# A change to a kernel

A Trainium2 kernel in Tile. Each change is traced through the code before it is run; then its result is given, and at the end why.

## The reference

~~~python
import numpy as np
import jax
import jax.numpy as jnp
def _softmax(x, axis=-1):
    return jax.nn.softmax(x, axis=axis)
def _gelu(x):
    return jax.nn.gelu(x, approximate=True)
def _silu(x):
    return jax.nn.silu(x)
def _sigmoid(x):
    return jax.nn.sigmoid(x)
def _layernorm(x, axis=-1, eps=1e-5):
    m = jnp.mean(x, axis=axis, keepdims=True)
    v = jnp.var(x, axis=axis, keepdims=True)
    return (x - m) / jnp.sqrt(v + eps)
def _scatter_add(tgt, idx, src, axis=0):
    return tgt.at[idx].add(src)
def _segment_sum(src, seg, n):
    return jax.ops.segment_sum(src, seg, n)
kernel_name = 'mk_adj_ffn_d1_adj_256_a23c91'
def setup_inputs(seed: int = 0):
    np.random.seed(seed)
    _w = jnp.asarray
    def _rec_inputs():
        import jax
        import jax.numpy as jnp
        _gk = jax.random.key(seed)
        x = -0.000929 + 1 * jax.random.normal(jax.random.fold_in(_gk, 1), (4096, 256), jnp.float32)
        _w = (1.0 + jnp.arange(4096, dtype=jnp.float32)) ** -0.5
        _w = _w / _w.mean()
        _pij = jnp.clip(0.0078125 * _w[:, None] * _w[None, :], 0.0, 1.0)
        _a = jax.random.uniform(jax.random.fold_in(_gk, 2), (4096, 4096)) < _pij
        adj = _a.astype(jnp.int32)
        return x, adj
    x, adj = _rec_inputs()
    def _L0_gnn_setup():
        import jax, jax.numpy as jnp
        import numpy as np
        N, IN_DIM, OUT_DIM, HEADS = (4096, 256, 256, 4)
        HEAD_DIM = OUT_DIM // HEADS
        NEG_INF = -9000000000000000.0
        LN_EPS = 1e-05
        key = jax.random.key(seed)
        ks = jax.random.split(key, 8)
        x = jax.random.normal(ks[0], (N, IN_DIM), dtype=jnp.float32)
        adj = jax.random.randint(ks[1], (N, N), 0, 2, dtype=jnp.int32)
        W = jax.random.normal(ks[2], (HEADS, IN_DIM, HEAD_DIM), dtype=jnp.float32) * (1.0 / np.sqrt(IN_DIM))
        a1 = jax.random.normal(ks[3], (HEADS, HEAD_DIM), dtype=jnp.float32) * (1.0 / np.sqrt(2 * HEAD_DIM))
        a2 = jax.random.normal(ks[4], (HEADS, HEAD_DIM), dtype=jnp.float32) * (1.0 / np.sqrt(2 * HEAD_DIM))
        Wr = jax.random.normal(ks[5], (IN_DIM, OUT_DIM), dtype=jnp.float32) * (1.0 / np.sqrt(IN_DIM))
        br = jax.random.normal(ks[6], (OUT_DIM,), dtype=jnp.float32) * 0.01
        gamma = jnp.ones((OUT_DIM,), dtype=jnp.float32)
        beta = jnp.zeros((OUT_DIM,), dtype=jnp.float32)
        return {'x': x, 'adj': adj, 'W': W, 'a1': a1, 'a2': a2, 'Wr': Wr, 'br': br, 'gamma': gamma, 'beta': beta}
    _L0_gnn_all = _L0_gnn_setup()
    _L0_gnn_in = {k: v for k, v in _L0_gnn_all.items() if k in ('W', 'a1', 'a2', 'Wr', 'br', 'gamma', 'beta', )}
    del _L0_gnn_all
    def _L0_ffn_setup():
        import jax, jax.numpy as jnp
        import numpy as np
        TOP_K = 2
        key = jax.random.key(seed)
        ks = jax.random.split(key, 4)
        B, L, D, H, E = (8, 4096, 256, 1024, 8)
        s = 0.02
        return {'x': jax.random.normal(ks[0], (B, L, D), jnp.float32), 'Wg': jax.random.normal(ks[1], (D, E), jnp.float32) * s, 'bg': jnp.zeros((E,), jnp.float32), 'W1': jax.random.normal(ks[2], (E, D, H), jnp.float32) * s, 'b1': jnp.zeros((E, H), jnp.float32), 'W2': jax.random.normal(ks[3], (E, H, D), jnp.float32) * s, 'b2': jnp.zeros((E, D), jnp.float32)}
    _L0_ffn_all = _L0_ffn_setup()
    _L0_ffn_in = {k: v for k, v in _L0_ffn_all.items() if k in ('Wg', 'bg', 'W1', 'b1', 'W2', 'b2', )}
    del _L0_ffn_all
    return {
        "x": x,
        "adj": adj,
        "L0_gnn_W": _L0_gnn_in["W"],
        "L0_gnn_a1": _L0_gnn_in["a1"],
        "L0_gnn_a2": _L0_gnn_in["a2"],
        "L0_gnn_Wr": _L0_gnn_in["Wr"],
        "L0_gnn_br": _L0_gnn_in["br"],
        "L0_gnn_gamma": _L0_gnn_in["gamma"],
        "L0_gnn_beta": _L0_gnn_in["beta"],
        "L0_ffn_Wg": _L0_ffn_in["Wg"],
        "L0_ffn_bg": _L0_ffn_in["bg"],
        "L0_ffn_W1": _L0_ffn_in["W1"],
        "L0_ffn_b1": _L0_ffn_in["b1"],
        "L0_ffn_W2": _L0_ffn_in["W2"],
        "L0_ffn_b2": _L0_ffn_in["b2"],
    }
def reference(x, adj, L0_gnn_W, L0_gnn_a1, L0_gnn_a2, L0_gnn_Wr, L0_gnn_br, L0_gnn_gamma, L0_gnn_beta, L0_ffn_Wg, L0_ffn_bg, L0_ffn_W1, L0_ffn_b1, L0_ffn_W2, L0_ffn_b2):
    import jax
    import jax.numpy as jnp
    def _L0_gnn_ref(x, adj, W, a1, a2, Wr, br, gamma, beta):
        import jax, jax.numpy as jnp
        import numpy as np
        N, IN_DIM, OUT_DIM, HEADS = (4096, 256, 256, 4)
        HEAD_DIM = OUT_DIM // HEADS
        NEG_INF = -9000000000000000.0
        LN_EPS = 1e-05
        h = jnp.einsum('nd,hdk->hnk', x, W)
        s_col = jnp.einsum('hnk,hk->hn', h, a1)
        s_row = jnp.einsum('hnk,hk->hn', h, a2)
        e = jax.nn.leaky_relu(s_row[:, :, None] + s_col[:, None, :], negative_slope=0.2)
        e = jnp.where(adj[None, :, :] > 0, e, NEG_INF)
        att = jax.nn.softmax(e, axis=-1)
        h_prime = jnp.einsum('hij,hjk->hik', att, h)
        out = jnp.transpose(h_prime, (1, 0, 2)).reshape(N, OUT_DIM)
        residual = x @ Wr + br
        y = jax.nn.elu(out) + residual
        mu = jnp.mean(y, axis=-1, keepdims=True)
        var = jnp.var(y, axis=-1, keepdims=True)
        return gamma * (y - mu) / jnp.sqrt(var + LN_EPS) + beta
    def _L0_ffn_ref(x, Wg, bg, W1, b1, W2, b2):
        import jax, jax.numpy as jnp
        import numpy as np
        TOP_K = 2
        B, L, D = x.shape
        E = W1.shape[0]
        xf = x.reshape(-1, D)
        gate_logits = xf @ Wg + bg
        top_w, top_i = jax.lax.top_k(gate_logits, TOP_K)
        top_w = jax.nn.softmax(top_w, axis=-1)
        w_dense = jnp.sum(jax.nn.one_hot(top_i, E, dtype=xf.dtype) * top_w[..., None], axis=1)
        out = jnp.zeros_like(xf)
        for e in range(E):
            h = jax.nn.gelu(xf @ W1[e] + b1[e], approximate=False)
            out = out + w_dense[:, e:e + 1] * (h @ W2[e] + b2[e])
        return out.reshape(B, L, D)
    x = x + _L0_gnn_ref(_layernorm(x, axis=-1), adj, L0_gnn_W, L0_gnn_a1, L0_gnn_a2, L0_gnn_Wr, L0_gnn_br, L0_gnn_gamma, L0_gnn_beta)
    x = x + _L0_ffn_ref((_layernorm(x, axis=-1))[None], L0_ffn_Wg, L0_ffn_bg, L0_ffn_W1, L0_ffn_b1, L0_ffn_W2, L0_ffn_b2)[0]
    return x
~~~

## The kernel

This version passes the check below. Parts that the changes do not touch are left out, as marked.

~~~python
from contextlib import ExitStack
from functools import partial
import concourse.bass as bass
import concourse.tile as tile
from concourse import bass_isa, mybir
from concourse._compat import with_exitstack
from concourse.bass import ts
from concourse.masks import make_identity
F32 = mybir.dt.float32
I32 = mybir.dt.int32
BF16 = mybir.dt.bfloat16
AF = mybir.ActivationFunctionType
OP = mybir.AluOpType
AX = mybir.AxisListType
PSUM = bass.MemoryType.PSUM
P = 128
EPS = 1e-5
SLOPE = 0.2
# ... lines 19 to 21 left out
CH = P
TT = 2 * CH
WT = 3 * CH
WARM = 37
LIST = 36 * CH
# ... lines 27 to 49 left out
):
    nc = tc.nc
    N, D = x.shape
    H, _, K = W.shape
    E, _, F = W1.shape
    NT = N // P
    DC = D // P
    FC = F // P
    B = 512
    NB = N // B
    HB = 2
    R = HB * B
    NR = N // R
    EARLY = -(-(2 * (N - R) - E * (TT - 1)) // TT)
# ... lines 64 to 66 left out
    LAG = 6
    W_1, W_2, ID, FIRST, RW = D, D + 1, D + 2, D + 3, D + 4
    TB = B // P
    HK = H * K
    Q = 32
    const = ctx.enter_context(tc.tile_pool(name="const", bufs=1))
    small = ctx.enter_context(tc.tile_pool(name="small", bufs=3))
    ident = const.tile([P, P], F32)
    make_identity(nc, ident)
    made = nc.cur_bb.bb.instructions[-1]
    lists = nc.dram_tensor("lists", [E * LIST, RW], F32, kind="Internal").ap()
    parts = nc.dram_tensor("parts", [NB, H, B], F32, kind="Internal").ap()
    residual = nc.dram_tensor("residual", [N, D], F32, kind="Internal").ap()
# ... lines 80 to 95 left out
    before = const.tile([P, P], BF16)
# ... lines 97 to 104 left out
        nc.vector.tensor_scalar(before, ahead, 0.0, None, op0=OP.is_gt)
# ... lines 106 to 109 left out
    def rstd_of(var, n, part=1.0):
        v = small.tile([P, n], F32, tag="v", name="v")
        nc.vector.tensor_scalar(v, var, part, EPS, op0=OP.mult, op1=OP.add)
# ... lines 113 to 122 left out
    def root_of(var, n, part=1.0, steps=3):
        v = small.tile([P, n], F32, tag="v", name="v")
        nc.vector.tensor_scalar(v, var, part, EPS, op0=OP.mult, op1=OP.add)
# ... lines 126 to 130 left out
        for _ in range(steps):
# ... lines 132 to 135 left out
    def moments(src):
        mv = small.tile([P, TB, 2], F32, tag="mv", name="mv")
# ... lines 138 to 142 left out
    def sums_of(name):
        return small.tile([P, TB], F32, tag=name, name=name)
    def spread(src, total, junk):
        off = sums_of("off")
# ... lines 147 to 154 left out
    moe = ctx.enter_context(tc.tile_pool(name="moe", bufs=1))
    fin = ctx.enter_context(tc.tile_pool(name="fin", bufs=1))
    ps = ctx.enter_context(tc.tile_pool(name="ps", bufs=1, space=PSUM))
    gam = fin.tile([P, D], F32)
    bet = fin.tile([P, D], F32)
    hbar = fin.tile([P, H // 2], F32)
    home = [fin]
    def large(name):
        return home[0].tile([P, TB, D], F32, tag="large", name=name, bufs=3)
    def first_large(name):
        return fin.tile([P, TB, D], F32, tag="first", name=name, bufs=2)
    def loaded(name):
        return fin.tile([P, TB, D], F32, tag="loaded", name=name, bufs=2)
    def residuals(name):
        return fin.tile([P, TB, D], F32, tag="residual", name=name, bufs=1)
    def bank(shape, name):
        return ps.tile(shape, F32, tag="bank", name=name, bufs=3)
    tiny = fin.tile([P, 1], F32)
    nc.vector.memset(tiny, TINY)
    xr0 = moe.tile([CH, 2, RW], F32)
    w10 = moe.tile([P, DC, F], F32)
    b1r = moe.tile([E * FC, P], F32)
# ... lines 177 to 183 stand in the diff
        return plans[0].tile(shape, dtype, name=name, bufs=1)
    def tables(tag, width):
        return {
            "expert": moe_tile(f"expert{tag}", [P, width]),
            "mark": moe_tile(f"mark{tag}", [P, width]),
            "own": moe_tile(f"own{tag}", [P, width, E]),
            "place": moe_tile(f"place{tag}", [P, width]),
            "rows": moe_tile(f"rows{tag}", [P, width]),
# ... lines 192 to 194 left out
            "parts": 3 if tag == "w" else 2,
            "upto": moe_tile(f"upto{tag}", [P, E]),
        }
    def whole(name, n, least):
        more = moe_tile(f"more{name}", [P, E, KT])
        less = moe_tile(f"less{name}", [P, E])
        nc.vector.tensor_scalar(less, n, least, None, op0=OP.subtract)
        nc.vector.tensor_tensor(
            more, less.unsqueeze(2).to_broadcast([P, E, KT]),
# ... lines 204 to 235 left out
            nc.vector.tensor_reduce(t["rows"], past, AX.X, OP.add)
            nc.vector.tensor_tensor(place, place, t["rows"], OP.add)
        nc.vector.tensor_scalar(place, place, float(TT), None, op0=OP.mult)
        nc.vector.tensor_tensor(past, own, n.unsqueeze(1).to_broadcast(wide), OP.mult)
        nc.vector.tensor_reduce(t["rows"], past, AX.X, OP.add)
        nc.vector.tensor_tensor(t["rows"], t["rows"], place, OP.subtract)
# ... lines 242 to 263 left out
    def plan_rest():
# ... lines 265 to 295 left out
            spare = moe_tile(f"spare{name}", [CH, width, t["parts"]])
# ... lines 297 to 315 left out
        for e in range(E):
            end = nc.values_load(
                ends[0:1, e : e + 1], engines=[mybir.EngineType.Pool],
                min_val=e * LIST, max_val=e * LIST + N,
                skip_runtime_bounds_check_because="a list holds each token at most once",
# ... lines 321 to 325 left out
    def after(ins, other, reason):
        tc.add_manual_dep(
            ins, other.name,
# ... lines 329 to 332 left out
    def queue(ins):
        if last[0] is not None:
            tc.add_manual_dep(
                ins.ins, last[0],
                mybir.DependencyInfo(
                    mybir.DependencyClass.NoSync, mybir.DependencyReason.DATA
                ),
# ... lines 340 to 349 stand in the diff
            t["int"][0:1, row, i : i + 1], engines=[mybir.EngineType.SP],
            min_val=0, max_val=top, skip_runtime_bounds_check_because=why,
        )
    def load_rows_of(t, i, xr):
        rows = t["parts"] * CH
        first = entry(t, 1, i, E * LIST - WT)
        ins = nc.sync.dma_start(
            xr, lists[bass.ds(first, rows), :].rearrange("(c p) d -> p c d", p=CH)
        ).ins
        for i in listed:
            after(ins, i, "rows of the tile")
    def load_blocks_of(t, i, xb, known):
        first = entry(t, 1, i, E * LIST - WT)
        rows = lists[bass.ds(first, t["parts"] * CH), :]
        begun = [nc.sync.dma_start(known, rows[:, D:].rearrange("(c p) d -> p c d", p=CH))]
        for c in range(DC):
# ... lines 366 to 370 left out
        for ins in begun:
# ... lines 372 to 376 left out
    with ExitStack() as layer:
        gat = layer.enter_context(tc.tile_pool(name="gat", bufs=1))
        wall = gat.tile([P, DC, HK + 2 * H], F32)
        wr = gat.tile([P, DC, D], F32)
        brm = gat.tile([P, D], F32)
        ab = large("ab").rearrange("p t d -> p (t d)")[:, : 2 * HK]
        ab = ab.rearrange("p (s k) -> p s k", s=2)
        nc.scalar.dma_start(ab[:, 0], over_partitions(a1, HK))
        nc.scalar.dma_start(ab[:, 1], over_partitions(a2, HK))
        for c in range(DC):
            nc.scalar.dma_start(
                wall[:, c, :HK].rearrange("p (h k) -> p h k", h=H),
                W[:, ts(c, P), :].rearrange("h p k -> p h k"),
            )
        nc.scalar.dma_start(wr, Wr.rearrange("(c p) d -> p c d", p=P))
        nc.scalar.dma_start(brm, over_partitions(br, D))
        def rest_of_loads():
            nc.gpsimd.dma_start(wg[:, :, :E], Wg.rearrange("(c p) e -> p c e", p=P))
            nc.gpsimd.dma_start(bgb, over_partitions(bg, E))
            nc.gpsimd.dma_start(gam, over_partitions(gamma, D))
            nc.gpsimd.dma_start(bet, over_partitions(beta, D))
# ... lines 398 to 404 stand in the diff
                pr = large("wa").rearrange("p t d -> p (t d)")[:, : 2 * HK]
                pr = pr.rearrange("p (s k) -> p s k", s=2)
                nc.vector.tensor_tensor(
                    pr, wall[:, c : c + 1, :HK].to_broadcast([P, 2, HK]), ab, OP.mult
                )
                nc.vector.tensor_reduce(
                    wall[:, c, HK:], pr.rearrange("p s (h k) -> p (s h) k", h=H), AX.X, OP.add
                )
            sq = gat.tile([P, DC, H], F32)
            nc.vector.tensor_tensor(sq, wall[:, :, HK : HK + H], wall[:, :, HK : HK + H], OP.mult)
            pl = bank([P, H], "plim")
            for c in range(DC):
# ... lines 417 to 422 stand in the diff
                flag, wide, 0.5 * SPREAD, None, op0=OP.is_gt
            ).ins
        er0 = gat.tile([P, HB, H, B], F32)
        er1 = gat.tile([P, HB, H, B], F32)
        first_masks = er1[:, 0].rearrange("p h r -> p (h r)").bitcast(BF16)
        first_masks = first_masks.rearrange("p (t r) -> p t r", t=TB)
        first_adj = er1[:, 1].rearrange("p h r -> p (h r)").bitcast(I32)
        first_adj = first_adj.rearrange("p (t r) -> p t r", t=2)
        ha = gat.tile([P, NT, HK], F32)
        unit = gat.tile([P, NT, H, HB + 1], F32)
        nc.gpsimd.memset(unit, 0.0)
        sums = gat.tile([P, DC, NB], F32)
        eb = gat.tile([P, NT, H], F32)
        acc = [
            [
                ps.tile([P, B], F32, tag=f"acc{half}{i}", name=f"acc{half}{i}")
                for i in range(H // 2)
            ]
            for half in range(HB)
        ]
        den = ps.tile([P, B], F32, tag="den")
        nc.vector.memset(den, 0.0)
        turned = {}
        def warm_up(n):
            idle = acc[1][1]
            for i in range(n):
                nc.tensor.matmul(
                    idle, all1, all1[:, :1].to_broadcast([P, B]), start=(i == 0), stop=(i == n - 1)
                )
        def rows_loaded(b):
            xb = loaded("xb")
            if b == 0:
                for t in range(TB):
                    nc.sync.dma_start(xb[:, t, :], x[ts(t, P), :])
            else:
                nc.sync.dma_start(xb, rows_of(x, b))
            return xb
        def measured(b, xb=None):
            if xb is None:
# ... lines 462 to 494 stand in the diff
                marks[f"turned{b}"] = nc.scalar.activation(
# ... lines 496 to 502 stand in the diff
            here = slice(b * TB, (b + 1) * TB)
# ... lines 504 to 545 stand in the diff
            if apart:
                nc.scalar.activation(eb[:, here, :], cols, AF.Exp, scale=1.0 - SLOPE)
                nc.vector.tensor_scalar(turn, rows, 0.0, None, op0=OP.max)
                nc.scalar.activation(part, part, AF.Exp, scale=SLOPE - 1.0)
# ... lines 550 to 555 stand in the diff
            cols, rows = sc[:, :, :H], sc[:, :, H:]
            phs = [acc[t // 2][t % 2][:, : HK + 2 * H] for t in range(TB)]
            for t in range(TB):
                for c in range(DC):
                    nc.tensor.matmul(
# ... lines 561 to 570 stand in the diff
            )
            nc.scalar.activation(part, part, AF.Exp, scale=SLOPE - 1.0)
            store_parts(0, part, nc.sync)
            ed = unit[:, :TB, :, 1]
            nc.scalar.activation(ed, cols, AF.Exp, scale=SLOPE)
            nc.scalar.activation(eb[:, :TB, :], cols, AF.Exp, scale=1.0 - SLOPE)
        def factor_first():
            ed = unit[:, :TB, :, 1]
            phs = [acc[t // 2][t % 2][:, : HK + 2 * H] for t in range(TB)]
            for t in range(TB):
                marks["h"] = nc.vector.tensor_tensor(
                    ha[:, t, :].rearrange("p (h k) -> p h k", h=H),
                    phs[t][:, :HK].rearrange("p (h k) -> p h k", h=H),
                    ed[:, t].unsqueeze(2).to_broadcast([P, H, K]), OP.mult,
                ).ins
        def residual_first():
            rb = residuals("rb")
            for t in range(0, TB, 2):
                pr = bank([P, 2, D], "pr")
                for k in range(2):
                    for c in range(DC):
                        nc.tensor.matmul(
                            pr[:, k, :], turned[0][:, c, ts(t + k, P)], wr[:, c, :],
                            start=(c == 0), stop=(c == DC - 1),
                        )
                nc.vector.tensor_tensor(
                    rb[:, t : t + 2, :], pr, brm.unsqueeze(1).to_broadcast([P, 2, D]), OP.add
                )
# ... lines 599 to 605 stand in the diff
                parts[b].rearrange("h (t p) -> h t p", p=P),
                sp,
            )
        def load_rows(er, b, n, queue_of):
            queue_of.dma_start(
                er.rearrange("p s h r -> p (s h r)"), over_partitions(parts[b], n * H * B)
            )
        def mean_of_h():
            xm = small.tile([P, DC], F32, tag="xm", name="xm", bufs=1)
            nc.vector.tensor_reduce(xm, sums, AX.X, OP.add)
            nc.vector.tensor_scalar(xm, xm, 1.0 / N, None, op0=OP.mult)
# ... lines 617 to 626 stand in the diff
            nc.sync.dma_start(
                at,
                adjT[j * P : (j + n) * P, rows.start : rows.stop].rearrange(
                    "(t p) i -> p t i", p=P
                ),
            )
            return at
        def rows_of_head(w, j, half, h):
            for g in range(K // Q):
                here = h % 2 * K + g * Q
                queue(nc.tensor.matmul(
                    acc[half][h // 2][here : here + Q, :],
                    ha[:, j, h * K + g * Q : h * K + (g + 1) * Q], w[half][h],
                    start=(j == 0), stop=(j == NT - 1),
                ))
        def weights_of_head(w, j, half, h):
            here = PLACE[h] * Q
            queue(nc.tensor.matmul(
                den[here : here + HB, :], unit[:, j, h, 1 - half : 1 - half + HB], w[half][h],
# ... lines 646 to 662 stand in the diff
                nc.vector.reciprocal(z[:, :, h : h + 2], pd[:, :, PLACE[h] : PLACE[h] + 2, :HB])
            return z
        def list_rows(xe, y, total, junk):
            off, square = spread(y, total, junk)
            yield
            r = rstd_of(square, TB, 1.0 / D)
            nc.vector.tensor_tensor(off, off, r, OP.mult)
            for t in range(TB):
                nc.scalar.activation(
                    xe[:, t, :D], y[:, t, :], AF.Identity,
                    bias=off[:, t : t + 1], scale=r[:, t : t + 1],
                )
            yield
        def route_rows(b, xe):
            n = xe.shape[1]
            turned_rows = []
            if not ordered[0]:
                yield
            for g in range(0, n, TB):
                xT = large("xT").rearrange("p t d -> p (t d)")
                turned_rows.append(xT.rearrange("p (c i) -> p c i", c=DC))
                for c in range(DC):
                    pt = bank([P, B], "ptx")
# ... lines 686 to 719 left out
            for k in range(2):
# ... lines 721 to 726 left out
                f = small.tile([P, n], F32, tag="first", name="first")
                nc.vector.tensor_reduce(f, o, AX.X, OP.max)
                nc.vector.tensor_tensor(
                    o, o, f.unsqueeze(2).to_broadcast(full), OP.is_equal
# ... lines 731 to 737 left out
            nc.vector.tensor_tensor(d, m[:, 1, :], m[:, 0, :], OP.subtract)
            th = small.tile([P, n], F32, tag="th", name="th")
            nc.scalar.activation(th, d, AF.Tanh, scale=0.5)
# ... lines 741 to 743 left out
            nc.vector.tensor_scalar(xe[:, :, W_2], th, 0.5, 0.5, op0=OP.mult, op1=OP.add)
            nc.vector.scalar_tensor_tensor(
                xe[:, :, ID], p1, 0.0, token[:, b * TB : b * TB + n], op0=OP.mult, op1=OP.add
            )
            yield
# ... lines 749 to 754 stand in the diff
                order_of(nc.tensor.matmul(
                    pk[:, t + 1 :, :], all1,
                    on[:, t : t + 1, :].to_broadcast([P, n - t, E]),
                    start=False, stop=(t == n - 1),
                ))
            if not ordered[0]:
                yield
            rank = small.tile(full, F32, tag="rank", name="rank", bufs=2)
            nc.vector.tensor_tensor(
                rank, pk[:, :n], filled.unsqueeze(1).to_broadcast(full), OP.add
            )
            nc.vector.tensor_tensor(filled, filled, pk[:, n], OP.add)
            nc.vector.tensor_tensor(
                oh, oh, rank.unsqueeze(1).to_broadcast([P, 2, n, E]), OP.mult
# ... lines 769 to 771 left out
            at = small.tile([P, 2, n], I32, tag="at", name="at")
            nc.vector.tensor_copy(at, pos)
            if b == 0:
                missed = small.tile([P, 2, E], F32, tag="missed", name="missed", bufs=1)
                nc.vector.tensor_tensor(
                    missed, rank[:, :2], starts.unsqueeze(1).to_broadcast([P, 2, E]),
                    OP.subtract,
# ... lines 779 to 782 left out
                nc.vector.tensor_tensor(
                    missed, token[:, :2].unsqueeze(2).to_broadcast([P, 2, E]), missed,
                    OP.subtract,
                )
                po = bank([CH, E], "po")
                hit = home[0].tile([P, 2, E, CH], BF16, tag="large", name="hit", bufs=3)
                for t in range(2):
                    nc.vector.tensor_tensor(
                        hit[:, t], across.unsqueeze(1).to_broadcast([P, E, CH]),
                        missed[:, t].unsqueeze(2).to_broadcast([P, E, CH]), OP.is_equal,
                    )
# ... lines 794 to 803 stand in the diff
                for k in range(2):
                    ins = nc.gpsimd.indirect_dma_start(
                        lists, bass.IndirectOffsetOnAxis(ap=at[:, k, t : t + 1], axis=0),
                        xe[:, t, :], None,
                    ).ins
                    for i in listed:
                        tc.declare_no_dep(ins, i.name, reason="other places of the lists")
                    listed.append(ins)
# ... lines 812 to 831 stand in the diff
                    a * HB + half, u[:, half], z[:, :, :, half], xe[:, ts(half, TB)]
                )
            yield from route_rows(a * HB, xe)
        def rows_listed():
            return fin.tile([P, HB * TB, RW], F32, tag="xe", name="xe", bufs=1)
        def finish_block(b, u, z, xe):
            xb = loaded("xf")
            nc.scalar.copy(xb, bet.unsqueeze(1).to_broadcast([P, TB, D]))
            nc.gpsimd.dma_start(xb, rows_of(x, b), accum_op=OP.add)
# ... lines 841 to 854 stand in the diff
                    yield
            m = large("m")
            nc.scalar.activation(m, y, AF.Relu, scale=-1.0)
            nc.scalar.activation(m, m, AF.Exp, scale=-1.0)
            yield
            nc.vector.scalar_tensor_tensor(y, y, 0.0, m, op0=OP.max, op1=OP.add)
            total = sums_of("total")
            for t in range(TB):
                nc.vector.scalar_tensor_tensor(
                    y[:, t, :], y[:, t, :], 0.0, rb[:, t, :], op0=OP.add, op1=OP.add,
                    accum_out=total[:, t : t + 1],
                )
            off, square = spread(y, total, m)
            yield
            r = rstd_of(square, TB, 1.0 / D)
            for t in range(TB):
                nc.vector.scalar_tensor_tensor(
                    y[:, t, :], y[:, t, :], off[:, t : t + 1], gam, op0=OP.add, op1=OP.mult
# ... lines 873 to 882 left out
        def loads_of(b, room):
            xb, rb = loaded("xf"), room("rb")
# ... lines 885 to 887 left out
        def sums_out():
            u = fin.tile([P, HB, H // 2, B], F32, tag="u", name="u", bufs=1)
            ud = fin.tile([P, B], F32, tag="ud", name="ud", bufs=1)
# ... lines 891 to 907 left out
        def last_block(b, u, z, given, xe):
            xb, rb = given
            y = large("y")
            for t in range(0, TB, 2):
                pt = bank([P, 2, HK], "ptr")
# ... lines 913 to 926 left out
            ins = nc.vector.tensor_tensor(y, y, rb, OP.add).ins
# ... lines 928 to 931 left out
            mv = moments(y)
# ... lines 933 to 936 left out
            r, _ = root_of(mv[:, :, 1], TB)
# ... lines 938 to 943 left out
            mv = moments(y)
            r, _ = root_of(mv[:, :, 1], TB)
# ... lines 946 to 960 left out
        def load_mask(a, j):
            at = load_adj(gat, range(a * R, (a + 1) * R), j, 1, 3)
            am = gat.tile([P, R], BF16, tag="am", name="am", bufs=3)
            mask_of(at[:, 0], am)
            return am
        def mask_of(at, am):
            nc.scalar.activation(am, at, AF.Relu, scale=2.0)
# ... lines 968 to 970 left out
        marks = {}
# ... lines 972 to 999 left out
        with tc.If(general > 0) as chosen:
            with tc.tile_pool(name="gen", bufs=2) as work:
# ... lines 1002 to 1008 left out
                for b in range(NB):
                    mine = range(b * B, (b + 1) * B)
                    rows, top = er0[:, 0], er0[:, 1]
                    load_rows(er0[:, :1], b, 1, nc.scalar)
                    nc.vector.memset(top, -BIG)
                    for j in range(NT):
                        if j % 2 == 0:
                            at = load_adj(work, mine, j, 2, 2)
                        off = work.tile([P, B], F32, tag="off", name="off", bufs=1)
# ... lines 1018 to 1028 left out
                    nc.vector.scalar_tensor_tensor(
                        mx, mx, SLOPE, mx, op0=OP.mult, op1=OP.max
                    )
                    for j in range(NT):
                        if j % 2 == 0:
                            at = load_adj(work, mine, j, 2, 2)
                        off = work.tile([P, B], F32, tag="off", name="off", bufs=1)
# ... lines 1036 to 1044 left out
                        nc.vector.scalar_tensor_tensor(
                            w, w, SLOPE, w, op0=OP.mult, op1=OP.max
# ... lines 1047 to 1058 left out
                home[0] = fin
        fresh()
        with chosen.Else():
            with tc.tile_pool(name="sep", bufs=2) as work:
                def weigh(er, am, j, halves):
                    these = slice(halves[0], halves[-1] + 1)
                    mask = am.rearrange("p (s r) -> p s r", s=HB)
                    w = [[] for half in range(HB)]
                    for h in range(H):
                        wh = work.tile([P, HB, B], F32, tag="w", name="w", bufs=10)
                        nc.vector.scalar_tensor_tensor(
                            wh[:, these], er[:, these, h], eb[:, j, h : h + 1], mask[:, these],
                            op0=OP.max, op1=OP.min,
                        )
                        for half in range(HB):
                            w[half].append(wh[:, half])
                    return w
                both = list(range(HB))
# ... lines 1077 to 1105 stand in the diff
                            first_tile()
                        if j == 20 and a + 1 < NR:
                            later = ers[(a + 1) % 2]
                            load_rows(later, (a + 1) * HB, HB, nc.scalar)
                    if a == 0:
                        mean_of_h()
                    er = later
# ... lines 1113 to 1118 stand in the diff
        nch = t["parts"]
        if t is early:
            xr, known = early_rows[i], early_rows[i][:, :, D:]
        else:
            xr = work.tile([P, DC, t["parts"] * CH // Q, Q], F32, tag="xr", name="xr")
            known = work.tile([CH, t["parts"], RW - D], F32, tag="known", name="known")
# ... lines 1125 to 1127 left out
        nc.sync.dma_start(b2b, b2[bass.ds(e, 1)].to_broadcast([CH, D]))
        if t is early and i == 0:
            w1 = w10
        else:
            w1 = work.tile([P, DC, F], F32, tag="w1", name="w1")
            load_first(t, i, w1)
        w2 = work.tile([P, FC, D], F32, tag="w2", name="w2")
        nc.sync.dma_start(w2, W2[bass.ds(e, 1)].rearrange("o (c p) d -> p (o c) d", p=P))
        job = {"t": t, "i": i, "xr": xr, "known": known, "w1": w1, "w2": w2, "nch": nch, "b2b": b2b}
        job["last"] = t is rest and i == SURE - 1
# ... lines 1138 to 1140 left out
    def prepare(job):
# ... lines 1142 to 1147 left out
        bias = work.tile([P, FC], F32, tag="bias", name="bias", bufs=3)
        nc.vector.tensor_reduce(bias, bo, AX.X, OP.add)
        bufs, mine = (1, "_last") if job["last"] else (EARLY + LAG, "")
# ... lines 1151 to 1170 left out
        job.update(bias=bias, ids=ids, share=share)
    def turn(job):
# ... lines 1173 to 1178 left out
        xT = work.tile([P, DC, nch * CH], F32, tag="xT", name="xT")
# ... lines 1180 to 1184 left out
        for c in range(DC):
            pt = bank([P, nch * CH], "pt")
# ... lines 1187 to 1194 left out
    def up(job, xT):
        nch = job["nch"]
        hT = work.tile([P, FC, nch * CH], F32, tag="hT", name="hT")
        for f in range(FC):
            tag = ("acc00", "acc01", "acc10")[turns[0] % 3]
            ph = ps.tile([P, nch * CH], F32, tag=tag, name="ph")
# ... lines 1201 to 1212 left out
    def down(job, hT):
        w2, ids, share, nch, b2b = (job[k] for k in ("w2", "ids", "share", "nch", "b2b"))
        b2s = []
        for k in range(nch):
            bufs, mine = (2, "_last") if job["last"] else (4, "")
# ... lines 1218 to 1251 left out
    ordered[0] = True
    u, ud = sums_out()
# ... lines 1254 to 1259 left out
        for half in range(HB):
# ... lines 1261 to 1282 left out
    xT = turn(job)
    for i in range(len(todo)):
# ... lines 1285 to 1289 left out
        if nxt:
            xT = turn(nxt)
# ... lines 1292 to 1320 left out
def kernel(**inputs):
# ... lines 1322 to 1326 left out
    for name in _INS:
# ... lines 1328 to 1330 left out
        args.append(
            nc.dram_tensor(f"in_{name}", a.shape, mybir.dt.from_np(a.dtype), kind="ExternalInput").ap()
# ... lines 1333 to 1338 left out
~~~

## The check

Each version is built for the chip and then run in the instruction-level simulator with its race detector on. The run must end, and the outputs must be finite and agree with the reference within bounds. A version can fail by a data race, a semaphore race, a deadlock, NaN or inf, wrong values, a read of memory that it has not written, or a refusal by the build. The simulator fills memory that was never written with NaN and refuses most reads of bytes that still belong to an earlier tile. Tile gives a tile its slot at its first write; tiles of one tag take their slots in the order in which the code first writes them, while other ready work may be reordered; a deadlock over slots is found when the kernel is built. The race detector takes semaphore waits and drains, with what follows from them, as order. Queue order serves between TensorE's matmuls and transposes, except in the row-tile case below; on another engine it does not order a compute instruction's write after an earlier compute instruction's read, whatever the distance. It also counts as data races, when nothing orders them, two engines on one PSUM bank and 32-partition quadrant, reads included; two matmuls from different row tiles of one tiling mode into one bank and quadrant; and two Pool instructions in which different Q7 cores both read or both write the same 16 partitions, the cores being counted from each operand's start partition. A wait on an engine's compute instruction covers its earlier compute instructions. Most reads of SBUF or PSUM bytes last written under another tensor's name are refused, padding included.

## Change 1, to the kernel above

~~~diff
--- before.py
+++ after.py
@@ -177,7 +177,7 @@
     bT = moe.tile([P, FC, E], F32)
     def turn_biases():
         pb = bank([P, E * FC], "pb")
-        nc.tensor.transpose(pb, b1r, ident[: E * FC, : E * FC])
+        order_of(nc.tensor.transpose(pb, b1r, ident[: E * FC, : E * FC]))
         nc.vector.tensor_copy(bT, pb.rearrange("p (e f) -> p f e", e=E))
     plans = [moe]
     def moe_tile(name, shape, dtype=F32):
@@ -340,10 +340,11 @@
                 reason="the order of the tiles in TensorE",
             )
         last[0] = ins.ins.name
-    ordered = [False]
+    ordered, strict = [False], [False]
     def order_of(ins):
-        if ordered[0]:
+        if ordered[0] or strict[0]:
             queue(ins)
+        return ins.ins
     why = "the table holds nothing else"
     def entry(t, row, i, top):
         return nc.values_load(
@@ -398,7 +399,8 @@
             nc.gpsimd.dma_start(b1r, b1.rearrange("e (c p) -> (e c) p", p=P))
         all1f = gat.tile([P, P], F32)
         nc.vector.memset(all1f, 1.0)
-        limit = gat.tile([P, H], F32)
+        limits = gat.tile([P, 2 * H], F32)
+        limit = limits[:, H:]
         flag = gat.tile([P, 1], I32)
         def scores_weights():
             for c in range(DC):
@@ -417,6 +419,7 @@
                 nc.tensor.matmul(pl, all1f, sq[:, c, :], start=(c == 0), stop=(c == DC - 1))
             r, v = root_of(pl, H, 1.01 * D, steps=1)
             nc.vector.tensor_tensor(limit, v, r, OP.mult)
+            nc.vector.tensor_scalar(limits[:, :H], limit, -1.0, None, op0=OP.mult)
             wide = gat.tile([P, 1], F32)
             nc.vector.tensor_reduce(wide, limit, AX.X, OP.max)
             marks["flag"] = nc.vector.tensor_scalar(
@@ -462,33 +465,26 @@
                 xb = rows_loaded(b)
             mv = moments(xb)
             r, _ = root_of(mv[:, :, 1], TB)
-            off = None
-            if b < 2:
-                off = sums_of("off")
-                marks["off"] = nc.vector.scalar_tensor_tensor(
-                    off, mv[:, :, 0], -1.0, r, op0=OP.mult, op1=OP.mult
-                ).ins
-            return xb, mv, r, off
-        def norm_block(b, found=None):
-            xb, mv, r, off = found or measured(b)
-            pt = [bank([P, B], f"pt{c}") for c in range(DC)]
-            for t in range(TB):
-                xn = fin.tile([P, D], F32, tag="xn", name="xn", bufs=2)
-                if off is not None:
-                    nc.scalar.activation(
-                        xn, xb[:, t, :], AF.Identity, bias=off[:, t : t + 1],
-                        scale=r[:, t : t + 1],
-                    )
-                else:
-                    nc.vector.tensor_scalar(
-                        xn, xb[:, t, :], mv[:, t, 0:1], r[:, t : t + 1],
-                        op0=OP.subtract, op1=OP.mult,
-                    )
-                for c in range(DC):
-                    ins = nc.tensor.transpose(pt[c][:, ts(t, P)], xn[:, ts(c, P)], ident).ins
-                if b == 0 and t % 2:
-                    with tc.issue_after(ins):
-                        warm_up(5 - t)
+            off = sums_of("off")
+            marks["off"] = nc.vector.scalar_tensor_tensor(
+                off, mv[:, :, 0], -1.0, r, op0=OP.mult, op1=OP.mult
+            ).ins
+            return xb, r, off
+        def normal_row(found, t):
+            xb, r, off = found
+            nc.scalar.activation(
+                xb[:, t, :], xb[:, t, :], AF.Identity, bias=off[:, t : t + 1],
+                scale=r[:, t : t + 1],
+            )
+        def turn_row(pt, xb, t):
+            for c in range(DC):
+                ins = order_of(nc.tensor.transpose(
+                    pt[c][:, ts(t, P)], xb[:, t, ts(c, P)], ident
+                ))
+            return ins
+        def banks_turned():
+            return [bank([P, B], f"pt{c}") for c in range(DC)]
+        def keep_turned(b, pt):
             xT = (first_large if b < 2 else large)("xT")
             xT = xT.rearrange("p t d -> p (t d)").rearrange("p (c i) -> p c i", c=DC)
             for c in range(DC):
@@ -496,7 +492,30 @@
                     xT[:, c, :], pt[c], AF.Copy, accum_out=sums[:, c, b : b + 1]
                 ).ins
             turned[b] = xT
+        def norm_block(b, found=None):
+            found = found or measured(b)
+            pt = banks_turned()
+            for t in range(TB):
+                normal_row(found, t)
+                ins = turn_row(pt, found[0], t)
+                if b == 0 and t % 2:
+                    with tc.issue_after(ins):
+                        warm_up(5 - t)
+            keep_turned(b, pt)
+        def norm_steps(b):
+            found = measured(b)
+            yield
+            for t in range(TB):
+                normal_row(found, t)
+            yield
+            pt = banks_turned()
+            for t in range(TB):
+                turn_row(pt, found[0], t)
+            keep_turned(b, pt)
         def project_block(b, apart):
+            for _ in project_steps(b, apart):
+                pass
+        def project_steps(b, apart):
             xT = turned[b]
             sc = small.tile([P, TB, 2 * H], F32, tag="sc", name="sc")
             rb = residuals("rb")
@@ -504,42 +523,41 @@
             cols, rows = sc[:, :, :H], sc[:, :, H:]
             if not apart:
                 nc.vector.memset(unit[:, here, :, 1], 1.0)
-            for t in range(TB):
-                ph = bank([P, HK + 2 * H], "ph")
-                for c in range(DC):
-                    nc.tensor.matmul(
-                        ph, xT[:, c, ts(t, P)], wall[:, c, :],
-                        start=(c == 0), stop=(c == DC - 1),
-                    )
-                mine = ha[:, b * TB + t, :].rearrange("p (h k) -> p h k", h=H)
-                h4 = ph[:, :HK].rearrange("p (h k) -> p h k", h=H)
-                if apart:
-                    nc.vector.tensor_tensor(
-                        sc[:, t, :H], ph[:, HK : HK + H], limit, OP.subtract
-                    )
-                    nc.vector.tensor_tensor(
-                        sc[:, t, H:], ph[:, HK + H :], limit, OP.add
-                    )
-                    ed = unit[:, b * TB + t, :, 1]
-                    nc.scalar.activation(ed, sc[:, t, :H], AF.Exp, scale=SLOPE)
-                    nc.vector.tensor_tensor(
-                        mine, h4, ed.unsqueeze(2).to_broadcast([P, H, K]), OP.mult
-                    )
-                else:
-                    nc.vector.tensor_copy(sc[:, t, :], ph[:, HK:])
-                    nc.scalar.copy(mine, h4)
-                if t % 2 == 0:
-                    pr = bank([P, 2, D], "pr")
-                for c in range(DC):
-                    nc.tensor.matmul(
-                        pr[:, t % 2, :], xT[:, c, ts(t, P)], wr[:, c, :],
-                        start=(c == 0), stop=(c == DC - 1),
-                    )
-                if t % 2:
-                    nc.vector.tensor_tensor(
-                        rb[:, t - 1 : t + 1, :], pr,
-                        brm.unsqueeze(1).to_broadcast([P, 2, D]), OP.add,
-                    )
+            for t0 in range(0, TB, 2):
+                pair = range(t0, t0 + 2)
+                phs = [bank([P, HK + 2 * H], "ph") for t in pair]
+                for t in pair:
+                    for c in range(DC):
+                        order_of(nc.tensor.matmul(
+                            phs[t - t0], xT[:, c, ts(t, P)], wall[:, c, :],
+                            start=(c == 0), stop=(c == DC - 1),
+                        ))
+                pr = bank([P, 2, D], "pr")
+                for t in pair:
+                    for c in range(DC):
+                        order_of(nc.tensor.matmul(
+                            pr[:, t - t0, :], xT[:, c, ts(t, P)], wr[:, c, :],
+                            start=(c == 0), stop=(c == DC - 1),
+                        ))
+                for t in pair:
+                    ph = phs[t - t0]
+                    mine = ha[:, b * TB + t, :].rearrange("p (h k) -> p h k", h=H)
+                    h4 = ph[:, :HK].rearrange("p (h k) -> p h k", h=H)
+                    if apart:
+                        nc.vector.tensor_tensor(sc[:, t, :], ph[:, HK:], limits, OP.add)
+                        ed = unit[:, b * TB + t, :, 1]
+                        nc.scalar.activation(ed, sc[:, t, :H], AF.Exp, scale=SLOPE)
+                        nc.vector.tensor_tensor(
+                            mine, h4, ed.unsqueeze(2).to_broadcast([P, H, K]), OP.mult
+                        )
+                    else:
+                        nc.vector.tensor_copy(sc[:, t, :], ph[:, HK:])
+                        nc.scalar.copy(mine, h4)
+                nc.vector.tensor_tensor(
+                    rb[:, t0 : t0 + 2, :], pr,
+                    brm.unsqueeze(1).to_broadcast([P, 2, D]), OP.add,
+                )
+                yield
             nc.gpsimd.dma_start(rows_of(residual, b), rb)
             part = small.tile([P, H, TB], F32, tag="part", name="part")
             turn = part.rearrange("p h t -> p t h")
@@ -550,6 +568,8 @@
             else:
                 nc.vector.tensor_copy(eb[:, here, :], cols)
                 nc.vector.tensor_copy(turn, rows)
+            if strict[0]:
+                yield
             store_parts(b, part, nc.scalar if b == 1 else nc.gpsimd)
         def project_first():
             sc = small.tile([P, TB, 2 * H], F32, tag="sc", name="sc")
@@ -561,10 +581,7 @@
                         phs[t], turned[0][:, c, ts(t, P)], wall[:, c, :],
                         start=(c == 0), stop=(c == DC - 1),
                     )
-                nc.vector.tensor_tensor(rows[:, t], phs[t][:, HK + H :], limit, OP.add)
-                nc.vector.tensor_tensor(
-                    cols[:, t], phs[t][:, HK : HK + H], limit, OP.subtract
-                )
+                nc.vector.tensor_tensor(sc[:, t], phs[t][:, HK:], limits, OP.add)
             part = small.tile([P, H, TB], F32, tag="part", name="part")
             nc.vector.tensor_scalar(
                 part.rearrange("p h t -> p t h"), rows, 0.0, None, op0=OP.max
@@ -599,7 +616,7 @@
             nc.gpsimd.dma_start(rows_of(residual, 0), rb)
         def store_parts(b, part, queue_of):
             pp = bank([H * TB, P], "pp")
-            nc.tensor.transpose(pp, part.rearrange("p h t -> p (h t)"), ident)
+            order_of(nc.tensor.transpose(pp, part.rearrange("p h t -> p (h t)"), ident))
             sp = small.tile([H * TB, P], F32, tag="sp", name="sp")
             nc.scalar.copy(sp, pp)
             queue_of.dma_start(
@@ -617,10 +634,10 @@
             pm = bank([P, H // 2], "pm")
             for i in range(H // 2):
                 for c in range(DC):
-                    nc.tensor.matmul(
+                    order_of(nc.tensor.matmul(
                         pm[:, i : i + 1], wall[:, c, ts(i, P)], xm[:, c : c + 1],
                         start=(c == 0), stop=(c == DC - 1),
-                    )
+                    ))
             nc.vector.tensor_scalar(hbar, pm, TINY, None, op0=OP.mult)
         def load_adj(pool, rows, j, n, bufs):
             at = pool.tile([P, n, len(rows)], I32, tag="adj", name="adj", bufs=bufs)
@@ -646,17 +663,22 @@
                 start=(j == 0 and half == 0), stop=(j == NT - 1 and half == HB - 1),
             ))
         def attend(w, j, halves):
-            for half in halves:
-                for h in (1, 0):
-                    rows_of_head(w, j, half, h)
-            for half in halves:
-                for h in (1, 0):
-                    weights_of_head(w, j, half, h)
-                rows_of_head(w, j, half, 2)
-            for half in halves:
-                rows_of_head(w, j, half, 3)
-                for h in (3, 2):
-                    weights_of_head(w, j, half, h)
+            def first_heads():
+                for half in halves:
+                    for h in (1, 0):
+                        rows_of_head(w, j, half, h)
+            def other_heads():
+                for half in halves:
+                    for h in (1, 0):
+                        weights_of_head(w, j, half, h)
+                    rows_of_head(w, j, half, 2)
+                for half in halves:
+                    rows_of_head(w, j, half, 3)
+                    for h in (3, 2):
+                        weights_of_head(w, j, half, h)
+            parts = (first_heads, other_heads)
+            for add in reversed(parts) if j in (0, NT - 1) else parts:
+                add()
         def shares_of(pd):
             z = small.tile([P, TB, H, HB], F32, tag="z", name="z")
             for h in range(0, H, 2):
@@ -749,6 +771,8 @@
             on = small.tile([P, n + 1, E], BF16, tag="on", name="on", bufs=2)
             nc.vector.tensor_tensor(on[:, :n], oh[:, 0], oh[:, 1], OP.add)
             nc.vector.memset(on[:, n], 0.0)
+            if not ordered[0]:
+                yield
             pk = bank([P, n + 1, E], "pk")
             order_of(nc.tensor.matmul(pk, before, on, start=True, stop=False))
             for t in range(n):
@@ -794,10 +818,10 @@
                 yield
                 for e in range(E):
                     for t in range(2):
-                        nc.tensor.matmul(
+                        order_of(nc.tensor.matmul(
                             po[:, e : e + 1], hit[:, t, e, :], token16[:, t : t + 1],
                             start=(t == 0), stop=(t == 1),
-                        )
+                        ))
                 yield
                 nc.vector.tensor_copy(others, po)
             for t in range(n):
@@ -812,20 +836,19 @@
         def finish_blocks(a):
             u = fin.tile([P, HB, H // 2, B], F32, tag="u", name="u", bufs=1)
             ud = fin.tile([P, B], F32, tag="ud", name="ud", bufs=1)
-            for half in range(HB):
-                for i in range(H // 2):
+            nc.scalar.activation(ud, den, AF.Identity, bias=tiny)
+            for i in reversed(range(H // 2)):
+                for half in range(HB):
                     nc.scalar.activation(
                         u[:, half, i], acc[half][i], AF.Identity, bias=hbar[:, i : i + 1]
                     )
-            nc.scalar.activation(ud, den, AF.Identity, bias=tiny)
             yield
             pd = bank([P, TB, H, Q], "pd")
             for t in range(TB):
-                nc.tensor.transpose(
+                order_of(nc.tensor.transpose(
                     pd[:, t].rearrange("p h q -> p (h q)"), ud[:, ts(t, P)], ident
-                )
+                ))
             z = shares_of(pd)
-            yield
             xe = rows_listed()
             for half in range(HB):
                 yield from finish_block(
@@ -841,14 +864,16 @@
             rb = residuals("rb")
             nc.sync.dma_start(rb, rows_of(residual, b))
             y = large("y")
-            for t in range(TB):
-                if t % 2 == 0:
-                    pt = bank([P, 2, HK], "ptr")
+            pts = [bank([P, 2, HK], "ptr") for t in range(0, TB, 2)]
+            for t in range(TB):
                 for i in range(H // 2):
-                    nc.tensor.transpose(pt[:, t % 2, ts(i, P)], u[:, i, ts(t, P)], ident)
+                    order_of(nc.tensor.transpose(
+                        pts[t // 2][:, t % 2, ts(i, P)], u[:, i, ts(t, P)], ident
+                    ))
+            for t in range(TB):
                 for h in range(H):
                     nc.scalar.activation(
-                        y[:, t, ts(h, K)], pt[:, t % 2, ts(h, K)], AF.Copy,
+                        y[:, t, ts(h, K)], pts[t // 2][:, t % 2, ts(h, K)], AF.Copy,
                         scale=z[:, t, h : h + 1],
                     )
                 if t % 2:
@@ -1077,29 +1102,39 @@
                 ers = [er0, er1]
                 er = er0
                 pending = None
+                strict[0] = True
+                steps_of = {}
+                def prepare_at(s):
+                    for b in range(1, NB):
+                        at = s - NB // 2 * b
+                        if b > 1 and -5 <= at < -2:
+                            if at == -5:
+                                steps_of[b] = norm_steps(b)
+                            next(steps_of[b], None)
+                        if b == 1:
+                            at += 3
+                        if 0 <= at < 4:
+                            if at == 0:
+                                steps_of[b] = project_steps(b, True)
+                            next(steps_of[b], None)
+                for j in range(TB):
+                    am = first_masks[:, j]
+                    if j > 1:
+                        mask_of(first_adj[:, j - 2], am)
+                    attend(weigh(er, am, j, [0]), j, [0])
+                    prepare_at(j)
+                load_rows(er[:, 1:], 1, 1, nc.sync)
+                for j in range(TB):
+                    prepare_at(TB + j)
+                    attend(weigh(er, first_masks[:, j], j, [1]), j, [1])
                 for a in range(NR):
                     later = None
-                    for j in range(NT):
-                        if a == 0 and j % TB == 0 and j // TB + 2 < NB:
-                            norm_block(j // TB + 2)
-                        if a == 0 and j < TB:
-                            am = first_masks[:, j]
-                            if j > 1:
-                                mask_of(first_adj[:, j - 2], am)
-                            attend(weigh(er, am, j, [0]), j, [0])
-                            if j == TB - 1:
-                                project_block(1, True)
-                                load_rows(er[:, 1:], 1, 1, nc.sync)
-                                for i in range(TB):
-                                    attend(weigh(er, first_masks[:, i], i, [1]), i, [1])
-                            continue
-                        if a == 0 and j % TB == 0 and j // TB + 1 < NB:
-                            project_block(j // TB + 1, True)
+                    for j in range(0 if a else TB, NT):
                         attend(weigh(er, load_mask(a, j), j, both), j, both)
+                        if a == 0:
+                            prepare_at(TB + j)
                         if pending and j:
                             next(pending, None)
-                            if j % 2 and a + 1 == NR:
-                                next(pending, None)
                         if a == 1 and j == 1:
                             turn_biases()
                         if a + 1 == NR and j == 29:
@@ -1113,6 +1148,7 @@
                     if a + 1 < NR:
                         pending = finish_blocks(a)
                         next(pending)
+                strict[0] = False
     work = ctx.enter_context(tc.tile_pool(name="ffn", bufs=2))
     early_rows = [xr0]
     def fetch(t, i):
~~~

### Trace

1. Hunks in order.
- `turn_biases`: the transpose goes through `order_of`.
- `strict` flag: `order_of` queues when it is set, and now returns the instruction.
- `limits` [P, 2H] replaces `limit`, which becomes its upper half; the lower half is written with the negated limit.
- `measured`/`norm_block`: normalises in place in the `loaded` tile; `xn` is gone; new `norm_steps` generator.
- `project_block` wraps a generator, `project_steps`: pairs of tiles, two `ph` banks and one `pr` bank, a yield after each pair, and another before `store_parts` when strict.
- `project_first`: one add with `limits`.
- `store_parts`, `mean_of_h`, the `po` matmuls, `pd`, `pts`: ordered.
- `attend`: two groups, reversed at j = 0 and NT-1.
- `route_rows` gains a yield; `finish_blocks` evacuates `den` first and loses a yield; `finish_block` takes both `ptr` banks at once.
- The main loop: `prepare_at(s)`, two starting loops, then j from TB for a = 0. `strict` is cleared at the end.

2. Constants: N = 4096 and B = 512, so NB = 8, NB // 2 = 4, TB = 4, NT = 32, R = 1024, NR = 4. H = 4, K = 64, HK = 256, DC = 2.

3. `limits`. `limit = limits[:, H:]` is written by `nc.vector.tensor_tensor(limit, v, r, OP.mult)`; then `limits[:, :H]` is written from it times -1. The sum `ph[:, HK:] + limits` gives column scores minus limit and row scores plus limit, as the two former instructions did. One input is PSUM and one is SBUF, which is legal on VectorE. This closes.

4. In-place normalisation. ScalarE reads and writes `xb[:, t, :]` at the same addresses, elementwise. `off` is read through `off[:, t : t + 1]` after `measured` writes it, and Tile tracks that dependency. The transposes read the tile afterwards. Nothing else in the printed lines wants the raw rows from `xb`. This closes.

5. Banks under the strict queue. Is there a cycle over the three `bank` slots? A pair in `project_steps` takes ph, ph, pr: exactly 3. Each pair's readers (the add, the multiply, the `rb` add) stand before its yield, so a later bank waits only on readers whose own inputs are already earlier in the TensorE chain. `norm_steps` takes two banks in a single step and empties them in `keep_turned`. `finish_block` may hold one or two `ptr` banks across a yield, but all their transposes are already issued. `turn_biases` then still finds a third slot. No cycle shows.

6. `attend` reversed. At j = 0, half 0, the `den` matmuls start with `start=(j == 0 and half == 0)`, each head in its own quadrant by `PLACE[h] * Q`. The half 1 pass at j = 0 uses start False and accumulates. The Trainium skill's PSUM page puts a zero region at bank × written quadrants, so the four heads do not clear each other. `acc` uses 32-row outputs, one quadrant each. The order of groups changes no sum. This closes.

7. `prepare_at`, for b of 2 and above. at = s - 4b. Normal steps are at -5, -4, -3, project steps at 0 to 3. For b = 2: norms at s = 3, 4, 5, projection at s = 8 to 11. The main loop calls `prepare_at(TB + j)` after attending j, so s = 11 is j = 7, and j = 8 is the first tile that needs block 2. For b = 7, s = 28 to 31 is j = 24 to 27, before j = 28. Parts of blocks 2 and 3 are stored at s = 11 and 15, that is j = 7 and 11, before `load_rows(later, ...)` at j = 20. These close.

8. `prepare_at`, b = 1. at = s - 4, then `at += 3`, so at = s - 1. The generator is made at s = 1. Calls by hand:
- s = 0: at = -1, nothing.
- s = 1: at = 0, pair t0 = 0, yield.
- s = 2: at = 1, pair t0 = 2, yield.
- s = 3: at = 2, the loop ends, `rb` is sent out, `part` and `eb` are computed, then `if strict[0]: yield`.
- s = 4: at = 3, `store_parts(b, part, ...)`.

9. Where does s = 4 fall? The first loop is `for j in range(TB)` with `prepare_at(j)`: s = 0, 1, 2, 3. After it comes `load_rows(er[:, 1:], 1, 1, nc.sync)`, which reads `parts[1]`. Only then does the second loop run `prepare_at(TB + j)`, with j = 0 giving s = 4. So the read of `parts[1]` stands before its write in the code.

10. Can anything else have written `parts[1]`? The printed writer is `store_parts`, called from `project_first` with 0 and from `project_steps` with b. The old loop called `project_block(1, True)` immediately before the same `load_rows`, so block 1 was stored inside this loop; the diff removes that call. Lines 972 to 999 are left out, and the removed call indicates that this branch's block 1 store was not there. The general branch is the other side of `tc.If` and does not run together with this one. `parts` is an Internal DRAM tensor, without an input.

11. Does Tile repair the order? Dependencies follow the traced order, so the load carries no wait on a later store; the store instead becomes a write after a read and waits for the load. The load therefore fetches bytes of `parts[1]` that nothing has written, on every schedule. The simulator has filled them with NaN. The load's destination is `er[:, 1]`, which `weigh(er, first_masks[:, j], j, [1])` reads in all four trips and the main loop reads for half 1 of a = 0.

12. Remaining places. `finish_blocks` drops one yield and `route_rows` gains one, so the count per round stays level for an unordered pass. The second `next` for a = 3 is gone; what finishes an unexhausted generator lies partly in omitted lines and does not decide anything here. `first_masks` shares `er1`, whose load at j = 20 follows all mask reads.

13. Weighing. One fault is certain: the load of `parts[1]` precedes its only store by one step, since `at += 3` puts the fourth step at s = 4. Tile keeps that order, so no race arises and the build has no visible cause to object. The forecast is a read of DRAM that was never written, met early in the separable branch; a report as NaN is the near alternative.

Verdict before the run: it reads memory that it has not written, or goes out of bounds (chance of passing: 4 in 100).

### Result

The version produced NaN or inf.

~~~text
NonfiniteError: parts has 262144 nan elements, 100%
~~~

## Trying a fix

Steps 8 to 11 found it. The 262144 NaN elements, 100% of the read, are the H * B = 2048 values of `parts[1]` broadcast to P = 128 partitions. Shifting block 1 by 4 puts `store_parts` at s = 3, before the unchanged `load_rows`.

~~~diff
--- before.py
+++ after.py
@@ -1113,5 +1113,5 @@
                             next(steps_of[b], None)
                         if b == 1:
-                            at += 3
+                            at += 4
                         if 0 <= at < 4:
                             if at == 0:
~~~

Block 1 now has at = s, so its four steps fall at s = 0 to 3 and the store is traced before the load, which then waits for it. Step 0 needs `turned[1]`, likely made in left-out lines before the branch. At s = 3 the store's bank precedes block 2's `measured`, which takes no bank. The main new risk is a slot cycle in the strict TensorE order, or a fault in the later generators that the NaN hid. Chance of passing: 86 in 100.

The patched version passed the check.

The run confirms that block 1's four steps at s = 0 to 3 put the store ahead of the load, and that nothing else fails the check; the patched version was not run on a chip. It cures the fault and gives up only the one-trip delay of block 1's projection, whose four steps now stand one trip earlier. The load could instead follow `prepare_at(TB + j)` at j = 0. That `turned[1]` is ready at s = 0 rested on left-out lines.

## Why change 1 failed

Tile takes its dependencies from the order in which the code traces the accesses. A load traced before the store of the same bytes gets no wait on it; the store waits for the load instead. The passing kernel has the same load, protected by `project_block(1, True)` just before it.

A chip would be harmed too: the code reads Internal DRAM before its writer runs, so block 1's row factors would be whatever HBM held (not run).

The trace in hindsight. Steps 8, 9 and 11 decided it, and they hold. The class forecast in step 13 and the verdict missed: the checker reported the unwritten bytes as NaN at the read, while step 13 had ranked a report as NaN as "the near alternative". Step 10 leaned on left-out lines 972 to 999, inferring that no other store of block 1 exists; the 100% count settles that nothing had written the block before the load. Step 6 rested on `PLACE`, whose values are not printed, and step 12 on omitted ends of generators. The patched version leaves those places alone and passed in the simulator.

To carry over. When a straight call is turned into a generator advanced from a loop, count the advances up to each side effect that later code needs, here a DRAM store, and check that it falls before the first load that needs its bytes.
